# A change to a kernel

A Trainium2 kernel in Tile for eight cores. Each change is traced through the code before it is run; then its result is given, and at the end why.

## The inputs

From the reference program:

~~~python
kernel_name = 'mk_xattn_seq_d2_seqx_r4_65101f'
~~~

The reference program's inputs, by name, type and shape, before any split over the cores:

~~~text
x: bfloat16 [32, 128, 1024]
ctx_4096: bfloat16 [32, 128, 1024]
mask_Bx1x4096_ff1: bfloat16 [32, 1, 1024]
L0_xattn_W_in: bfloat16 [384, 128]
L0_xattn_b_in: bfloat16 [384]
L0_xattn_W_out: bfloat16 [128, 128]
L0_xattn_b_out: bfloat16 [128]
L1_xattn_W1: bfloat16 [6, 6]
L1_xattn_g1: bfloat16 [6]
L1_xattn_b1: bfloat16 [6]
L1_xattn_W2: bfloat16 [3, 6]
L1_xattn_g2: bfloat16 [3]
L1_xattn_b2: bfloat16 [3]
L1_xattn_W3: bfloat16 [1, 3]
L1_xattn_g3: bfloat16 [1]
L1_xattn_b3: bfloat16 [1]
~~~

## The kernel

This version passes the check below. Parts that the changes do not touch are left out, as marked.

~~~python
import numpy as np
from concourse import mybir
DT = mybir.dt
F32, BF16, F16, U16, I32 = DT.float32, DT.bfloat16, DT.float16, DT.uint16, DT.int32
ALU = mybir.AluOpType
ACT = mybir.ActivationFunctionType
AX = mybir.AxisListType
NCORE = 8
NB = 4
C = 128
T = 1024
NT = 8
K = 30
NSEG = 32
EPS = 1e-5
TINY = 1e-20
NEG = -1e9
GROUPS = [list(range(NCORE))]
def input_shard_spec():
    ax = ("core_a", "core_b", "hbm")
    return {
        "x": (ax, None, None),
        "ctx_4096": (ax, None, None),
        "mask_Bx1x4096_ff1": (ax, None, None),
    }
def kernel(tc, ins, outs):
    nc = tc.nc
    V, S, G, PE, SY = nc.vector, nc.scalar, nc.gpsimd, nc.tensor, nc.sync
# ... lines 29 to 34 left out
    for c in range(3):
        sel_np[:, c, :] = (u[None, :] == (16 * (p // 16) + 16)[:, None]) & (p % 16 == c)[:, None]
    nege_np = np.zeros((128, 3, K), np.float32)
    for c in range(3):
# ... lines 39 to 42 left out
    with (
        tc.sbuf_pool(name="const", bufs=1) as cp,
        tc.sbuf_pool(name="keep", bufs=1) as kp,
    ):
        ip_cm = tc.sbuf_pool(name="inp", bufs=1)
        ip = ip_cm.__enter__()
        top = kp.tile([128, NB * NT, 32], F32, name="top")
        h1s = kp.tile([128, 6, NB * 240], F32, name="h1s")
        xTs = kp.tile([128, NB, 32, 128], BF16, name="xTs")
        stf = kp.tile([128, 3, NB, 6], F32, name="stf")
        crs = kp.tile([128, 3, NB], F32, name="crs")
        f3 = kp.tile([128, 3, 240], F32, name="f3")
        xn = kp.tile([128, NB, T], BF16, name="xn")
        mhalf = ip.tile([128, 128], BF16, name="mhalf")
        V.memset(mhalf[:], -0.5)
        ctxb = ip.tile([128, NB, T], BF16, name="ctxb")
        for h in range(2):
            (SY, S)[h].dma_start(out=ctxb[:, 0, h * 512:(h + 1) * 512], in_=ctx_d[0, :, h * 512:(h + 1) * 512])
        table = ip.tile([128, NB, T], BF16, name="table")
        V.memset(table[:], 0.0)
        keys = []
        for i in range(3):
            kt = ip.tile([128, T], I32, name=f"key{i}")
            G.iota(kt[:], [[1, T]], base=0, channel_multiplier=0)
            keys.append(kt)
        constb = cp.tile([128, 128 + 3 * 144 + 3 * K], BF16, name="constb")
        G.dma_start(out=constb[:], in_=const_dram[:, :])
        ident = constb[:, 0:128]
        def sel(c, n):
            o = 128 + c * 144 + 16 - n
            return constb[:, o:o + 128]
        def nege(c):
            o = 128 + 3 * 144 + c * K
            return constb[0:3, o:o + K]
        winb = ip.tile([128, 3, 128], BF16, name="winb")
        SY.dma_start(out=winb[:], in_=ins["L0_xattn_W_in"][:, :].rearrange("(a o) c -> o a c", a=3))
        woutb = ip.tile([128, 128], BF16, name="woutb")
        SY.dma_start(out=woutb[:], in_=ins["L0_xattn_W_out"][:, :])
        brow = ip.tile([1, 512], BF16, name="brow")
        SY.dma_start(out=brow[0:1, 0:384], in_=ins["L0_xattn_b_in"][:].unsqueeze(0))
        SY.dma_start(out=brow[0:1, 384:512], in_=ins["L0_xattn_b_out"][:].unsqueeze(0))
        maskrow = ip.tile([1, NB * T], BF16, name="maskrow")
        SY.dma_start(out=maskrow[:], in_=mask_d[:, :, :].rearrange("b o t -> o (b t)"))
        SY.dma_start(out=ctxb[:, 1, :], in_=ctx_d[1, :, :])
# ... lines 87 to 91 left out
        identf = ip.tile([128, 128], F32, name="identf")
        SY.dma_start(out=identf[:], in_=ident_dram[:, :])
        prm_row = ip.tile([1, 80], BF16, name="prm_row")
        offs = {}
        o = 0
        for nm in ("W1", "g1", "b1", "W2", "g2", "b2", "W3", "g3", "b3"):
# ... lines 98 to 100 left out
            SY.dma_start(out=prm_row[0:1, o:o + n], in_=fl.unsqueeze(0))
            offs[nm] = o
            o += n
        for b in range(2, NB):
            SY.dma_start(out=ctxb[:, b, :], in_=ctx_d[b, :, :])
        ones_f = cp.tile([128, 128], F32, name="ones_f")
        V.memset(ones_f[:], 1.0 / 128.0)
        ones_b = cp.tile([1, 128], BF16, name="ones_b")
        V.memset(ones_b[:], 1.0)
        mhalf_t = cp.tile([128, 1], F32, name="mhalf_t")
        V.memset(mhalf_t[:], -0.5)
        prm = cp.tile([128, 80], F32, name="prm")
        wT = ip.tile([128, 4, 128], BF16, name="wT")
        wpad = ip.tile([128, 2, 2, 128], BF16, name="wpad")
        bcol = ip.tile([128, 5], F32, name="bcol")
        bvb = ip.tile([128, 1], BF16, name="bvb")
        bhl = ip.tile([1, 2, 128], BF16, name="bhl")
        bpad = ip.tile([1, 4, 128], BF16, name="bpad")
        e17 = ip.tile([1, 128], BF16, name="e17")
        maskcol = ip.tile([128, NB * 8], F32, name="maskcol")
        w1p = ip.tile([128, 6, 3], F32, name="w1p")
        rs = ip.tile([128, 6], F32, name="rs")
        wid1 = ip.tile([128, 18, 128], F32, name="wid1")
        wid2 = cp.tile([128, 21, 128], BF16, name="wid2")
        V.memset(wpad[:], 0.0)
        V.memset(bpad[:], 0.0)
# ... lines 127 to 129 left out
        V.tensor_scalar(bp[:, 0:2, :, 0:16], brow[0:1, 0:128].rearrange("p (a j d) -> p a j d", a=2, j=4),
                        0.25, None, op0=ALU.mult)
        V.memset(bp[:, 0:2, :, 17:18], 1.0)
        V.tensor_copy(bp[:, 2:4, :, 0:16], brow[0:1, 128:256].rearrange("p (a j d) -> p a j d", a=2, j=4))
        V.memset(bp[:, 2:4, :, 16:17], 1.0)
        with tc.psum_pool(name="ps0", bufs=2) as pp0:
            pr = pp0.tile([128, 80], F32, name="pr")
            PE.matmul(pr[:, 0:o], ones_b[:], prm_row[:, 0:o], start=True, stop=True)
            V.tensor_copy(prm[:, 0:o], pr[:, 0:o])
            wt = pp0.tile([128, 4, 128], BF16, name="wt")
            for a in range(3):
                PE.transpose(wt[:, a, :], winb[:, a, :], ident)
            PE.transpose(wt[:, 3, :], woutb[:], ident)
            V.tensor_copy(wT[:], wt[:])
            for a in range(2):
# ... lines 145 to 148 left out
            bc = pp0.tile([128, 512], F32, name="bc")
            for a in range(4):
                PE.matmul(bc[:, a:a + 1], bpad[0:1, a, :], ones_b[0:1, 0:1], start=True, stop=True)
            PE.matmul(bc[:, 4:5], brow[0:1, 256:384], ones_b[0:1, 0:1], start=True, stop=True)
            for i in range(NB * 8):
                PE.matmul(bc[:, 8 + i:9 + i], maskrow[0:1, i * 128:(i + 1) * 128], ones_b[0:1, 0:1],
                          start=True, stop=True)
            V.tensor_copy(bcol[:], bc[:, 0:5])
            V.tensor_copy(bvb[:], bc[:, 4:5])
            V.tensor_copy(maskcol[:], bc[:, 8:8 + NB * 8])
            bo = pp0.tile([1, 128], F32, name="bo")
            PE.matmul(bo[:], bvb[:], wT[:, 3, :], start=True, stop=False)
            PE.matmul(bo[:], ones_b[0:1, 0:1], brow[0:1, 384:512], start=False, stop=True)
            V.tensor_copy(bhl[:, 0, :], bo[:])
            V.tensor_tensor(bhl[:, 1, :], bo[:], bhl[:, 0, :], op=ALU.subtract)
        w1v = prm[:, offs["W1"]:offs["W1"] + 36].rearrange("p (j c) -> p j c", j=6)
        V.tensor_reduce(rs[:], w1v[:, :, 3:6], axis=AX.X, op=ALU.add)
        V.tensor_tensor(w1p[:], w1v[:, :, 0:3], w1v[:, :, 3:6], op=ALU.add)
        V.tensor_scalar(rs[:], rs[:], 1.0 / 3.0, None, op0=ALU.mult)
        V.tensor_tensor(w1p[:], w1p[:], rs[:].unsqueeze(2).to_broadcast([128, 6, 3]), op=ALU.subtract)
        V.tensor_scalar(w1p[:, :, 1:3], w1p[:, :, 1:3], 2.0, None, op0=ALU.mult)
        w1f = w1p[:].rearrange("p j c -> p (j c)")
        w1q = ip.tile([128, 6, 6], F32, name="w1q")
        V.tensor_tensor(w1q[:, :, 0:3], w1p[:], w1p[:], op=ALU.mult)
        for i, (c, d) in enumerate(((0, 1), (0, 2), (1, 2))):
            V.scalar_tensor_tensor(w1q[:, :, 3 + i], w1p[:, :, c], 2.0, w1p[:, :, d], op0=ALU.mult, op1=ALU.mult)
        def build_wid1():
            for i in range(18):
                G.tensor_scalar(wid1[:, i, :], identf[:], w1f[:, i:i + 1], None, op0=ALU.mult)
        def build_wid2():
            for i in range(18):
                G.tensor_scalar(wid2[:, i, :], ident, prm[:, offs["W2"] + i:offs["W2"] + i + 1], None, op0=ALU.mult)
            for i in range(3):
                G.tensor_scalar(wid2[:, 18 + i, :], ident, prm[:, offs["W3"] + i:offs["W3"] + i + 1], None,
                                op0=ALU.mult)
        def exchange(nm, mine, n, pool):
            every = pool.tile([128, NCORE, n], F32, name="ev_" + nm)
            with tc.collective(replica_groups=GROUPS, shared_outs=[every[:]], sems=1) as cc:
                (recv,) = cc.sems
                inc = cc.remote_dma_broadcast_einops(every[:], mine, remote_sem=recv, repeat="R p f -> S p R f")
                cc.wait_inc(recv, inc, acquire=[every[:]])
            return every
        def total(nm, every, n, pool):
            tot = pool.tile([128, n], F32, name="tot_" + nm)
            V.tensor_reduce(tot[:], every[:].rearrange("p r f -> p f r"), axis=AX.X, op=ALU.add)
            return tot
        def affine(nm, mean, e2, n, pool, goff, boff):
            var = pool.tile([128, n], F32, name="var_" + nm)
            V.tensor_tensor(var[:], mean, mean, op=ALU.mult)
            V.tensor_tensor(var[:], e2, var[:], op=ALU.subtract)
            V.tensor_scalar(var[:], var[:], 0.0, EPS, op0=ALU.max, op1=ALU.add)
            a = pool.tile([128, n], F32, name="a_" + nm)
            bb = pool.tile([128, n], F32, name="bb_" + nm)
            G.tensor_tensor(a[:], var[:], mhalf_t[:].to_broadcast([128, n]), op=ALU.pow)
            V.tensor_tensor(a[:], a[:], prm[:, goff:goff + n], op=ALU.mult)
            V.tensor_tensor(bb[:], mean, a[:], op=ALU.mult)
            V.tensor_tensor(bb[:], prm[:, boff:boff + n], bb[:], op=ALU.subtract)
            return a, bb
        def bn_coef(nm, mv, n, pool, psp, goff, boff):
            mine = pool.tile([128, 2, n], F32, name="mine_" + nm)
            V.tensor_copy(mine[:, 0, :], mv[:, :, 0])
            V.tensor_tensor(mine[:, 1, :], mv[:, :, 0], mv[:, :, 0], op=ALU.mult)
            V.tensor_tensor(mine[:, 1, :], mine[:, 1, :], mv[:, :, 1], op=ALU.add)
            ps = psp.tile([128, 2 * n], F32, name="bnp")
            PE.matmul(ps[:], ones_f[:], mine[:].rearrange("p a n -> p (a n)"), start=True, stop=True)
            snd = pool.tile([128, 2 * n], F32, name="snd_" + nm)
            V.tensor_scalar(snd[:], ps[:], 1.0 / NCORE, None, op0=ALU.mult)
            tot = total(nm, exchange(nm, snd[:], 2 * n, pool), 2 * n, pool)
            return affine(nm, tot[:, 0:n], tot[:, n:2 * n], n, pool, goff, boff)
        def bn_moments(mom, psp, tag):
            mvf = kp.tile([128, 3, 2], F32, name="mvf")
# ... lines 220 to 226 left out
            ps = psp.tile([128, 9], F32, name=tag)
            PE.matmul(ps[:], ones_f[:], mom[:], start=True, stop=True)
            snd = kp.tile([128, 9], F32, name="snd_1")
            V.tensor_scalar(snd[:], ps[:], 1.0 / NCORE, None, op0=ALU.mult)
            return exchange("b1", snd[:], 9, kp)
        def bn1_finish(every):
            tot = total("b1", every, 9, kp)
            pm = kp.tile([128, 6, 3], F32, name="pm1")
            pe = kp.tile([128, 6, 6], F32, name="pe1")
            mean = kp.tile([128, 6], F32, name="mean1")
            e2 = kp.tile([128, 6], F32, name="e21")
            V.tensor_tensor(pm[:], w1p[:], tot[:, 0:3].unsqueeze(1).to_broadcast([128, 6, 3]), op=ALU.mult)
            V.tensor_tensor(pe[:], w1q[:], tot[:, 3:9].unsqueeze(1).to_broadcast([128, 6, 6]), op=ALU.mult)
            V.tensor_reduce(mean[:], pm[:], axis=AX.X, op=ALU.add)
            V.tensor_reduce(e2[:], pe[:], axis=AX.X, op=ALU.add)
            return affine("b1", mean[:], e2[:], 6, kp, offs["g1"], offs["b1"])
        with (
            tc.sbuf_pool(name="w1", bufs=1) as wp1,
            tc.sbuf_pool(name="w2", bufs=2) as wp,
            tc.sbuf_pool(name="w3", bufs=3) as wp3,
            tc.psum_pool(name="psc", bufs=2) as psc,
            tc.psum_pool(name="psm", bufs=3) as psm,
            tc.psum_pool(name="psa", bufs=3) as psa,
        ):
            sqs, xbs, gts = {}, {}, {}
            def prep(b):
                sq = wp1.tile([128, T], F32, name="sq")
                hi = wp.tile([128, T], BF16, name="sqhi")
                lo = wp.tile([128, T], BF16, name="sqlo")
                S.activation(hi[:], ctxb[:, b, :], ACT.Square)
                S.activation(sq[:], ctxb[:, b, :], ACT.Square)
                (V if b == 0 else G).tensor_tensor(lo[:], sq[:], hi[:], op=ALU.subtract)
                sqs[b] = (hi, lo)
                xb = wp.tile([128, T], BF16, name="xb")
                SY.dma_start(out=xb[:], in_=x_d[b, :, :])
                xbs[b] = xb
            def score(Ti):
                b, t = divmod(Ti, NT)
                hi, lo = sqs[b]
                lhs = ctxb[:, b, t * 128:(t + 1) * 128]
                pss = []
                for h in range(2):
                    ps = psc.tile([128, 512], F32, name="sc")
                    sl = slice(h * 512, (h + 1) * 512)
                    PE.matmul(ps[:], mhalf[:], hi[:, sl], start=True, stop=False)
                    PE.matmul(ps[:], mhalf[:], lo[:, sl], start=False, stop=False)
                    PE.matmul(ps[:], lhs, ctxb[:, b, sl], start=False, stop=True)
                    pss.append(ps)
                return pss
            def make_keys(Ti, pss):
                kh = keys[Ti % 3][:].bitcast(F16)[:, 1::2]
                nb_ = wp3.tile([128, 1], F32, name="nb_")
                m8 = wp3.tile([128, 8], F32, name="m8")
                V.max(m8[:], pss[0][:, 0::4])
                V.tensor_scalar(nb_[:], m8[:, 3:4], -1.0, 2.0 ** -13, op0=ALU.mult, op1=ALU.add)
                for h in range(2):
                    S.activation(kh[:, h * 512:(h + 1) * 512], pss[h][:], ACT.Identity, bias=nb_[:])
            def select(Ti):
                kf = keys[Ti % 3][:].bitcast(F32)
                cand = wp3.tile([128, 264], F32, name="cand")
                cv = cand[:, 8:264].rearrange("p (r s) -> p r s", r=8)
                for j in range(NSEG):
                    V.max(cv[:, :, j], kf[:, j::NSEG])
                V.max(cand[:, 0:8], cand[:, 8 + 96:264])
                cur = cand[:, 0:104]
                for r in range(4):
                    tp = top[:, Ti, 8 * r:8 * r + 8]
                    V.max(tp, cur)
                    if r < 3:
                        V.match_replace(cur, tp, cur, -3.0e38)
            def gather(b, c4):
                if c4 == 0:
                    gts[b] = wp1.tile([128, 4, 960], BF16, name="gt")
                idx = wp.tile([128, 2, K], U16, name="idx")
                T0 = b * NT + 2 * c4
                G.tensor_copy(idx[:], top[:, T0:T0 + 2, :].bitcast(U16)[:, :, 0:2 * K:2])
                G.indirect_copy(
                    gts[b][:, c4, :],
                    table[:, b, :],
                    idx[:].rearrange("p a k -> p (a k)"),
                    i_know_this_is_slow=True)
            def relative(b, planes, p0, p1):
                gv = gts[b][:].rearrange("p c (i n) -> p c i n", n=16)
                for c in range(3):
                    for n in range(16):
                        PE.matmul(planes[c][:, p0 * 60:p1 * 60], sel(c, n), gv[:, p0:p1, :, n], start=(n == 0),
                                  stop=False)
                    for t in range(2 * p0, 2 * p1):
                        PE.matmul(planes[c][:, t * K:(t + 1) * K], ctxb[0:3, b, t * 128:(t + 1) * 128], nege(c),
                                  start=False, stop=(t == 2 * p1 - 1))
            def features(b):
                last = b == NB - 1
                if last:
                    pxy_ = psc.tile([128, 512], F32, name="sc")
                    pz_ = psc.tile([128, 512], F32, name="sc")
                    pxy = pxy_[:, 0:480].rearrange("p (a c) -> p a c", a=2)
                    pz = pz_[:, 0:240]
                else:
                    pxy = psm.tile([128, 2, 240], F32, name="m")[:]
                    pz = psm.tile([128, 240], F32, name="m")[:]
                planes = [pxy[:, 0, :], pxy[:, 1, :], pz]
                if last:
                    relative(b, planes, 0, 3)
                    yield
                    relative(b, planes, 3, 4)
                else:
                    relative(b, planes, 0, 4)
                f1 = lambda nm, k=1, dt=F32: wp1.tile([128, k, 240], dt, name=nm)
                xyz = f1("xyz", 3)
                sqr = f1("sqr", 3)
                S.activation(sqr[:, 0:2, :], pxy, ACT.Square)
                S.activation(sqr[:, 2, :], pz, ACT.Square)
                S.activation(xyz[:, 0:2, :], pxy, ACT.Copy)
                S.activation(xyz[:, 2, :], pz, ACT.Copy)
                s2 = f1("s2", 2)
                G.tensor_tensor(s2[:, 1, :], sqr[:, 0, :], sqr[:, 1, :], op=ALU.add)
                G.tensor_tensor(s2[:, 0, :], s2[:, 1, :], sqr[:, 2, :], op=ALU.add)
                sc = f1("scl", 2)
                G.tensor_scalar(sc[:], s2[:], TINY, None, op0=ALU.max)
                rt = f1("rt", 2)
                if last:
                    S.preload_act_table_set("sqrt_and_others")
                    S.activation(rt[:], sc[:], ACT.Sqrt)
                else:
                    S.preload_act_table_set("natural_log_exp_and_others")
                    S.activation(sc[:], sc[:], ACT.Ln)
                    S.activation(rt[:], sc[:], ACT.Exp, scale=0.5)
                yield
                yz = f1("yz", 2)
                xp = f1("xp")
                V.scalar_tensor_tensor(yz[:, 0, :], s2[:, 0, :], TINY, xyz[:, 2, :], op0=ALU.is_ge, op1=ALU.mult)
                V.scalar_tensor_tensor(yz[:, 1, :], s2[:, 1, :], TINY, xyz[:, 1, :], op0=ALU.is_ge, op1=ALU.mult)
                V.scalar_tensor_tensor(xp[:, 0, :], s2[:, 1, :], TINY, xyz[:, 0, :], op0=ALU.is_ge, op1=ALU.mult)
                ax = f1("ax")
                S.activation(ax[:], xp[:], ACT.Abs)
                den = f1("sqr", 3)
                G.tensor_tensor(den[:, 0, :], rt[:, 0, :], rt[:, 1, :], op=ALU.add)
                G.tensor_tensor(den[:, 1, :], rt[:, 1, :], ax[:, 0, :], op=ALU.add)
                rd = f1("scl", 2)
                if last:
                    V.reciprocal(rd[:], den[:, 0:2, :])
                else:
                    S.activation(rd[:], den[:, 0:2, :], ACT.Ln)
                    S.activation(rd[:], rd[:], ACT.Exp, scale=-1.0)
                aa = f1("aa", 2)
                (V if last else G).tensor_tensor(aa[:], yz[:], rd[:], op=ALU.mult)
                S.activation(aa[:], aa[:], ACT.Arctan)
                ge = f1("ge", 1, DT.int32)
                V.tensor_scalar(ge[:], xp[:], 0.0, None, op0=ALU.is_ge)
                hs = f1("hs")
                V.tensor_scalar(hs[:, 0, :], yz[:, 1, :], 0.0, 0.5, op0=ALU.is_ge, op1=ALU.subtract)
                yield
                ph = f1("ax")
                V.scalar_tensor_tensor(ph[:, 0, :], hs[:, 0, :], float(np.pi), aa[:, 1, :], op0=ALU.mult,
                                       op1=ALU.subtract)
                V.copy_predicated(ph[:, 0, :], ge[:, 0, :], aa[:, 1, :])
                fp = [rt[:, 0, :], aa[:, 0, :], ph[:, 0, :]]
                for c in range(3):
                    V.bn_stats(stf[:, c, b, :], fp[c])
                for i, (c, d) in enumerate(((0, 1), (0, 2), (1, 2))):
                    V.scalar_tensor_tensor(xyz[:, i, :], fp[c], 1.0, fp[d], op0=ALU.mult, op1=ALU.mult,
                                           accum_out=crs[:, i, b:b + 1])
                if last:
                    for c in range(3):
                        G.tensor_copy(f3[:, c, :], fp[c])
                    return
                yield
                yield from layer1(b, fp)
            def layer1(b, fp):
                for jj in range(3):
                    if jj and b < NB - 1:
                        yield
                    hp = psm.tile([128, 2, 240], F32, name="m")
                    for j2 in range(2):
                        for c in range(3):
                            PE.matmul(hp[:, j2, :], wid1[:, (2 * jj + j2) * 3 + c, :], fp[c],
                                      start=(c == 0), stop=(c == 2))
                    S.activation(h1s[:, 2 * jj:2 * jj + 2, b * 240:(b + 1) * 240], hp[:], ACT.Copy)
            def attention(b):
                zs = wp1.tile([128, T], F32, name="zs")
                zst = wp.tile([128, 2, 6], F32, name="zst")
                nrow = wp1.tile([1, T], BF16, name="nrow")
                G.tensor_scalar(nrow[:], maskrow[0:1, b * T:(b + 1) * T], 0.0, NEG, op0=ALU.is_le, op1=ALU.mult)
                for hf in range(2):
                    tok = slice(hf * 512, (hf + 1) * 512)
                    gl = slice(b * T + hf * 512, b * T + hf * 512 + 512)
                    cx = ctxb[:, b, tok]
                    qT = wp1.tile([128, 2, 512], BF16, name="qT")
                    kT = wp1.tile([128, 2, 512], BF16, name="kT")
                    q2T = wp1.tile([128, 2, 512], BF16, name="q2T")
                    for g in range(2):
                        ps = psm.tile([128, 512], F32, name="m")
                        PE.matmul(ps[:], wpad[:, 0, g, :], cx, start=True, stop=True)
                        S.activation(qT[:, g, :], ps[:], ACT.Identity, bias=bcol[:, g:g + 1])
                        ps = psm.tile([128, 512], F32, name="m")
                        PE.matmul(ps[:], wpad[:, 1, g, :], cx, start=True, stop=False)
                        PE.matmul(ps[:], e17[:], nrow[0:1, tok], start=False, stop=True)
                        S.activation(kT[:, g, :], ps[:], ACT.Identity, bias=bcol[:, 2 + g:3 + g])
                    va = wp.tile([128, 4, 8, 17], BF16, name="va")
                    ps = psm.tile([128, 4, 128], F32, name="m")
                    for pr_ in range(4):
                        PE.matmul(ps[:, pr_, :], ctxb[:, b, hf * 512 + pr_ * 128:hf * 512 + (pr_ + 1) * 128],
                                  wT[:, 2, :], start=True, stop=True)
                    S.activation(va[:, :, :, 0:16], ps[:].rearrange("p a (h d) -> p a h d", h=8), ACT.Copy)
                    G.memset(va[:, :, :, 16:17], 1.0)
                    nm = wp1.tile([128, 4, 2, 128], BF16, name="nm")
                    G.memset(nm[:], 0.0)
                    def tiles(lhs, rhs, j):
                        dst = psa.tile([128, 4, 2, 64], F32, name="att")
                        r = slice(32 * j, 32 * j + 32)
                        for pr_ in range(4):
                            for g in range(2):
                                for c2 in range(2):
                                    cs = slice(pr_ * 128 + c2 * 64, pr_ * 128 + c2 * 64 + 64)
                                    PE.matmul(dst[64 * c2:64 * c2 + 64, pr_, g, :], lhs[r, g, cs], rhs[r, g, cs],
                                              start=True, stop=True, tile_position=(32 * j, 64 * c2))
                        return dst
                    early = [tiles(qT, kT, j) for j in range(3)]
                    yield
                    for j in range(4):
                        V.tensor_reduce(nm[:, :, :, 32 * j + 16], early[j][:], axis=AX.X, op=ALU.max, negate=True)
                        if j == 0:
                            early.append(tiles(qT, kT, 3))
                    for g in range(2):
                        ps = psm.tile([128, 512], F32, name="m")
                        PE.matmul(ps[:], wpad[:, 0, g, :], cx, start=True, stop=False)
                        for pr_ in range(4):
                            PE.matmul(ps[:, pr_ * 128:(pr_ + 1) * 128], nm[:, pr_, g, :], ident,
                                      start=False, stop=(pr_ == 3))
                        S.activation(q2T[:, g, :], ps[:], ACT.Identity, bias=bcol[:, g:g + 1])
                    yield
                    pT = wp1.tile([128, 4, 4, 2, 64], BF16, name="pT")
# ... lines 459 to 461 left out
                    on = wp.tile([128, 4, 8, 16], BF16, name="on")
                    obs = []
                    for p2 in range(2):
                        ob = psm.tile([128, 2, 8, 17], F32, name="m")
# ... lines 466 to 474 left out
                    for p2 in range(2):
                        ob = obs[p2]
                        rc = wp.tile([128, 2, 8, 1], F32, name="rc")
# ... lines 478 to 484 left out
                    op_ = psm.tile([128, 512], BF16, name="m")
# ... lines 486 to 488 left out
                    oT = wp.tile([128, 512], BF16, name="oT")
                    S.activation(oT[:], op_[:], ACT.Copy)
                    zp = psm.tile([128, 512], F32, name="m")
                    PE.matmul(zp[:], wT[:, 3, :], oT[:], start=True, stop=False)
                    PE.matmul(zp[:], bhl[0:1, 0, :], maskrow[0:1, gl], start=False, stop=False)
                    PE.matmul(zp[:], bhl[0:1, 1, :], maskrow[0:1, gl], start=False, stop=False)
                    PE.matmul(zp[:], ident, xbs[b][:, tok], start=False, stop=True)
                    S.activation(zs[:, tok], zp[:], ACT.Copy)
                    yield
                    V.bn_stats(zst[:, hf, :], zs[:, tok])
                mv = wp.tile([128, 2], F32, name="mv")
                V.bn_aggr(mv[:], zst[:])
                ve = wp.tile([128, 1], F32, name="ve")
                rstd = wp.tile([128, 1], F32, name="rstd")
                nmr = wp.tile([128, 1], F32, name="nmr")
                G.tensor_scalar(ve[:], mv[:, 1:2], EPS, None, op0=ALU.add)
                G.tensor_tensor(rstd[:], ve[:], mhalf_t[:], op=ALU.pow)
                G.tensor_tensor(nmr[:], mv[:, 0:1], rstd[:], op=ALU.mult)
                G.tensor_scalar(nmr[:], nmr[:], -1.0, None, op0=ALU.mult)
                S.activation(xn[:, b, :], zs[:], ACT.Identity, bias=nmr[:], scale=rstd[:])
                yield
                for h4 in range(8):
                    ps = psm.tile([128, 4, 128], F32, name="m")
                    for hh in range(4):
                        h = h4 * 4 + hh
                        for q in range(4):
                            PE.matmul(ps[32 * q:32 * q + 32, hh, :], xn[:, b, h::32], ident,
                                      start=True, stop=True, tile_position=(0, 32 * q))
                    S.activation(xTs[:, b, h4 * 4:h4 * 4 + 4, :], ps[:], ACT.Copy)
            prep(0)
            make_keys(0, score(0))
            make_keys(1, score(1))
            att = []
            feat = []
            for Ti in range(NB * NT):
                b, t = divmod(Ti, NT)
                if t == 0:
                    att.append(attention(b))
                if t == 4 and b + 1 < NB:
                    prep(b + 1)
                pss = score(Ti + 2) if Ti + 2 < NB * NT else None
                select(Ti)
                tc.no_sync_barrier()
                if pss is not None:
                    make_keys(Ti + 2, pss)
                if t % 2 == 1:
                    gather(b, t // 2)
                if Ti == 2:
                    build_wid1()
                if Ti == 4:
                    build_wid2()
                if Ti == NB * NT - 1:
                    break
                if Ti == NB * NT - 2:
                    fl = features(NB - 1)
                    next(fl)
# ... lines 545 to 551 left out
            for _ in fl:
                pass
            mom = kp.tile([128, 9], F32, name="mom")
            send1 = bn_moments(mom, psm, "m")
            for gen in att:
                for _ in gen:
                    pass
            for _ in layer1(NB - 1, [f3[:, c, :] for c in range(3)]):
                pass
            a1, c1 = bn1_finish(send1)
        ip_cm.__exit__(None, None, None)
        COLS = NB * 240
        NCOL = NB * 256
        NQ, QC = 4, 64
        with (
            tc.sbuf_pool(name="p2", bufs=1) as q1,
        ):
            attp = q1.tile([128, NCOL], BF16, name="attp")
            ki = top[:].rearrange("p t k -> p (t k)").bitcast(I32)
            codes = {}
            bds = [q1.tile([128, 128, QC], BF16, name=f"bd{i}") for i in range(3)]
# ... lines 573 to 575 left out
            def onehot_hi(b, pool):
                cb = slice(b * 256, (b + 1) * 256)
                ci = pool.tile([128, 256], I32, name="ci")
                cbf = pool.tile([128, 256], BF16, name="cbf")
                cpp = pool.tile([128, 256], BF16, name="cpp")
                ohhi = pool.tile([128, 32, 256], BF16, name="ohhi")
                V.tensor_scalar(ci[:], ki[:, cb], 5, 31, op0=ALU.logical_shift_right, op1=ALU.bitwise_and)
                V.tensor_copy(cbf[:], ci[:])
                V.transpose(cpp[:], cbf[:])
                for j in range(32):
                    V.tensor_scalar(ohhi[:, j, :], cpp[:], float(j), None, op0=ALU.is_equal)
                return ohhi
            def onehot_lo(b):
                cb = slice(b * 256, (b + 1) * 256)
                ci = q1.tile([128, 256], I32, name="ci_l")
                cbf = q1.tile([128, 256], BF16, name="cbf_l")
                cpp = q1.tile([128, 256], BF16, name="cpp_l")
                ohlo = q1.tile([128, NQ, 32, QC], BF16, name="ohlo")
# ... lines 594 to 599 left out
                return ohlo
            def spread(ohlo, qt):
                bd = bds[nbd[0] % 3]
                nbd[0] += 1
                for q in range(4):
                    r = slice(32 * q, 32 * q + 32)
                    (SY if q % 2 == 0 else G).dma_start(out=bd[r, r, :], in_=ohlo[r, qt, :, :])
                return bd
            with tc.sbuf_pool(name="mlp", bufs=1) as mp, tc.sbuf_pool(name="mlp2", bufs=2) as mp2, \
                    tc.psum_pool(name="psb", bufs=1) as pb:
                g1 = mp.tile([128, 6, COLS], BF16, name="g1")
# ... lines 611 to 613 left out
                st2 = mp.tile([128, 3, 2, 6], F32, name="st2")
                h2 = [[pb.tile([128, 480], F32, name=f"h2_{i}_{s}") for s in range(2)] for i in range(3)]
# ... lines 616 to 622 left out
                mv2 = mp.tile([128, 3, 2], F32, name="mv2")
# ... lines 624 to 626 left out
                g2 = mp.tile([128, 3, COLS], BF16, name="g2")
# ... lines 628 to 632 left out
                st3 = mp.tile([128, 1, 2, 6], F32, name="st3")
# ... lines 634 to 641 left out
                mv3 = mp.tile([128, 1, 2], F32, name="mv3")
                V.bn_aggr(mv3[:, 0, :], st3[:, 0])
                a3, c3_ = bn_coef("b3", mv3, 1, mp, pb, offs["g3"], offs["b3"])
                for b in range(NB):
                    lg = mp2.tile([128, NT, K], F32, name="lg")
# ... lines 647 to 649 left out
                    mx = mp2.tile([128, NT], F32, name="mx")
# ... lines 651 to 653 left out
                    sm = mp2.tile([128, NT], F32, name="sm")
                    V.tensor_reduce(sm[:], lg[:], axis=AX.X, op=ALU.add)
                    V.reciprocal(sm[:], sm[:])
                    attb = mp2.tile([128, NT, 32], BF16, name="attb")
# ... lines 658 to 671 left out
            ):
                rcvs = [fp_.tile([128, NCORE * T // 2], BF16, name=f"rcv{i}") for i in range(2)]
                every_d = nc.dram_tensor("every_dram", [NB - 1, NCORE, C, T], BF16)
                nout = [0]
                def agg(b, t0, nt):
                    cs = slice(t0 * 8, (t0 + nt) * 8)
                    xq = xn[:, b, :].rearrange("p (t q g j) -> p j t g q", t=NT, q=4, g=8)
                    ag = [pag.tile([128, 256], F32, name=f"ag{j}") for j in range(4)]
# ... lines 680 to 710 left out
                for b in range(NB):
# ... lines 712 to 717 left out
                    for qt in range(NQ):
                        bd = bd0[qt] if b == 0 and qt < 3 else spread(ohlo, qt)
                        for i in range(4):
                            ps = pat.tile([128, 4, 4, 32], F32, name="atp")
# ... lines 722 to 737 left out
~~~

## The check

Each version is built for the chip and then run in the instruction-level simulator with its race detector on. The run must end, and the outputs must be finite and agree with the reference within bounds. A version can fail by a data race, a semaphore race, a deadlock, NaN or inf, wrong values, a read of memory that it has not written, or a refusal by the build. The simulator fills memory that was never written with NaN and refuses most reads of bytes that still belong to an earlier tile. Tile gives a tile its slot at its first write; tiles of one tag take their slots in the order in which the code first writes them, while other ready work may be reordered; a deadlock over slots is found when the kernel is built.

## Change 1, to the kernel above

~~~diff
--- before.py
+++ after.py
@@ -51,7 +51,6 @@
         xTs = kp.tile([128, NB, 32, 128], BF16, name="xTs")
         stf = kp.tile([128, 3, NB, 6], F32, name="stf")
         crs = kp.tile([128, 3, NB], F32, name="crs")
-        f3 = kp.tile([128, 3, 240], F32, name="f3")
         xn = kp.tile([128, NB, T], BF16, name="xn")
         mhalf = ip.tile([128, 128], BF16, name="mhalf")
         V.memset(mhalf[:], -0.5)
@@ -120,7 +119,7 @@
         maskcol = ip.tile([128, NB * 8], F32, name="maskcol")
         w1p = ip.tile([128, 6, 3], F32, name="w1p")
         rs = ip.tile([128, 6], F32, name="rs")
-        wid1 = ip.tile([128, 18, 128], F32, name="wid1")
+        wid1 = [ip.tile([128, 6, 128], F32 if c == 0 else F16, name=f"wid1_{c}") for c in range(3)]
         wid2 = cp.tile([128, 21, 128], BF16, name="wid2")
         V.memset(wpad[:], 0.0)
         V.memset(bpad[:], 0.0)
@@ -167,14 +166,14 @@
         V.tensor_scalar(rs[:], rs[:], 1.0 / 3.0, None, op0=ALU.mult)
         V.tensor_tensor(w1p[:], w1p[:], rs[:].unsqueeze(2).to_broadcast([128, 6, 3]), op=ALU.subtract)
         V.tensor_scalar(w1p[:, :, 1:3], w1p[:, :, 1:3], 2.0, None, op0=ALU.mult)
-        w1f = w1p[:].rearrange("p j c -> p (j c)")
         w1q = ip.tile([128, 6, 6], F32, name="w1q")
         V.tensor_tensor(w1q[:, :, 0:3], w1p[:], w1p[:], op=ALU.mult)
         for i, (c, d) in enumerate(((0, 1), (0, 2), (1, 2))):
             V.scalar_tensor_tensor(w1q[:, :, 3 + i], w1p[:, :, c], 2.0, w1p[:, :, d], op0=ALU.mult, op1=ALU.mult)
         def build_wid1():
-            for i in range(18):
-                G.tensor_scalar(wid1[:, i, :], identf[:], w1f[:, i:i + 1], None, op0=ALU.mult)
+            for c in range(3):
+                for j in range(6):
+                    G.tensor_scalar(wid1[c][:, j, :], identf[:], w1p[:, j, c:c + 1], None, op0=ALU.mult)
         def build_wid2():
             for i in range(18):
                 G.tensor_scalar(wid2[:, i, :], ident, prm[:, offs["W2"] + i:offs["W2"] + i + 1], None, op0=ALU.mult)
@@ -249,27 +248,51 @@
             tc.psum_pool(name="psa", bufs=3) as psa,
         ):
             sqs, xbs, gts = {}, {}, {}
+            wsel = wp1.tile([96, 128], BF16, name="wsel")
+            V.memset(wsel[:], 0.0)
+            for i in range(3):
+                V.memset(wsel[32 * i:32 * i + 1, :], 1.0)
+            nm = wp1.tile([128, 4, 2, 128], BF16, name="nm")
+            V.memset(nm[:], 0.0)
+            vas = [wp1.tile([128, 4, 8, 17], BF16, name=f"va{i}") for i in range(2)]
+            for va in vas:
+                V.memset(va[:, :, :, 16:17], 1.0)
             def prep(b):
                 sq = wp1.tile([128, T], F32, name="sq")
-                hi = wp.tile([128, T], BF16, name="sqhi")
-                lo = wp.tile([128, T], BF16, name="sqlo")
+                hi = wp1.tile([128, T], BF16, name="sqhi")
+                lo = wp1.tile([128, T], BF16, name="sqlo")
                 S.activation(hi[:], ctxb[:, b, :], ACT.Square)
                 S.activation(sq[:], ctxb[:, b, :], ACT.Square)
                 (V if b == 0 else G).tensor_tensor(lo[:], sq[:], hi[:], op=ALU.subtract)
-                sqs[b] = (hi, lo)
                 xb = wp.tile([128, T], BF16, name="xb")
                 SY.dma_start(out=xb[:], in_=x_d[b, :, :])
                 xbs[b] = xb
+                if b == 0:
+                    sqs[b] = [(mhalf[:], hi), (mhalf[:], lo)]
+                    return
+                parts = wp.tile([96, T], BF16, name="parts")
+                nsq = wp1.tile([128, T], F32, name="sq")
+                for h in range(2):
+                    sl = slice(h * 512, (h + 1) * 512)
+                    ps = psm.tile([128, 512], F32, name="m")
+                    PE.matmul(ps[:], mhalf[:], hi[:, sl], start=True, stop=False)
+                    PE.matmul(ps[:], mhalf[:], lo[:, sl], start=False, stop=True)
+                    S.activation(parts[:, sl], ps[0:96, :], ACT.Copy)
+                    S.activation(nsq[0:96, sl], ps[0:96, :], ACT.Copy)
+                for i in (1, 2):
+                    r = slice(0, 96 - 32 * i)
+                    G.tensor_tensor(nsq[r, :], nsq[r, :], parts[r, :], op=ALU.subtract)
+                    S.activation(parts[r, :], nsq[r, :], ACT.Copy)
+                sqs[b] = [(wsel[:], parts)]
             def score(Ti):
                 b, t = divmod(Ti, NT)
-                hi, lo = sqs[b]
                 lhs = ctxb[:, b, t * 128:(t + 1) * 128]
                 pss = []
                 for h in range(2):
                     ps = psc.tile([128, 512], F32, name="sc")
                     sl = slice(h * 512, (h + 1) * 512)
-                    PE.matmul(ps[:], mhalf[:], hi[:, sl], start=True, stop=False)
-                    PE.matmul(ps[:], mhalf[:], lo[:, sl], start=False, stop=False)
+                    for i, (w, rows) in enumerate(sqs[b]):
+                        PE.matmul(ps[:], w, rows[:, sl], start=(i == 0), stop=False)
                     PE.matmul(ps[:], lhs, ctxb[:, b, sl], start=False, stop=True)
                     pss.append(ps)
                 return pss
@@ -305,39 +328,39 @@
                     table[:, b, :],
                     idx[:].rearrange("p a k -> p (a k)"),
                     i_know_this_is_slow=True)
-            def relative(b, planes, p0, p1):
+            def relative(b, c, plane, p0, p1):
                 gv = gts[b][:].rearrange("p c (i n) -> p c i n", n=16)
-                for c in range(3):
-                    for n in range(16):
-                        PE.matmul(planes[c][:, p0 * 60:p1 * 60], sel(c, n), gv[:, p0:p1, :, n], start=(n == 0),
-                                  stop=False)
-                    for t in range(2 * p0, 2 * p1):
-                        PE.matmul(planes[c][:, t * K:(t + 1) * K], ctxb[0:3, b, t * 128:(t + 1) * 128], nege(c),
-                                  start=False, stop=(t == 2 * p1 - 1))
+                for n in range(16):
+                    PE.matmul(plane[:, p0 * 60:p1 * 60], sel(c, n), gv[:, p0:p1, :, n], start=(n == 0), stop=False)
+                for t in range(2 * p0, 2 * p1):
+                    PE.matmul(plane[:, t * K:(t + 1) * K], ctxb[0:3, b, t * 128:(t + 1) * 128], nege(c),
+                              start=False, stop=(t == 2 * p1 - 1))
             def features(b):
                 last = b == NB - 1
-                if last:
-                    pxy_ = psc.tile([128, 512], F32, name="sc")
-                    pz_ = psc.tile([128, 512], F32, name="sc")
-                    pxy = pxy_[:, 0:480].rearrange("p (a c) -> p a c", a=2)
-                    pz = pz_[:, 0:240]
-                else:
-                    pxy = psm.tile([128, 2, 240], F32, name="m")[:]
-                    pz = psm.tile([128, 240], F32, name="m")[:]
-                planes = [pxy[:, 0, :], pxy[:, 1, :], pz]
-                if last:
-                    relative(b, planes, 0, 3)
-                    yield
-                    relative(b, planes, 3, 4)
-                else:
-                    relative(b, planes, 0, 4)
                 f1 = lambda nm, k=1, dt=F32: wp1.tile([128, k, 240], dt, name=nm)
                 xyz = f1("xyz", 3)
                 sqr = f1("sqr", 3)
-                S.activation(sqr[:, 0:2, :], pxy, ACT.Square)
-                S.activation(sqr[:, 2, :], pz, ACT.Square)
-                S.activation(xyz[:, 0:2, :], pxy, ACT.Copy)
-                S.activation(xyz[:, 2, :], pz, ACT.Copy)
+                def take(c, plane):
+                    S.activation(sqr[:, c, :], plane, ACT.Square)
+                    S.activation(xyz[:, c, :], plane, ACT.Copy)
+                if last:
+                    pa = psc.tile([128, 512], F32, name="sc")
+                    pb_ = psc.tile([128, 512], F32, name="sc")
+                    planes = [pa[:, 0:240], pa[:, 240:480], pb_[:, 0:240]]
+                    for c in range(3):
+                        relative(b, c, planes[c], 0, 3)
+                    yield
+                    for c in range(3):
+                        relative(b, c, planes[c], 3, 4)
+                    for c in range(3):
+                        take(c, planes[c])
+                else:
+                    for c in range(3):
+                        pl = psm.tile([128, 240], F32, name="m")
+                        relative(b, c, pl[:], 0, 4)
+                        take(c, pl[:])
+                        if c:
+                            yield
                 s2 = f1("s2", 2)
                 G.tensor_tensor(s2[:, 1, :], sqr[:, 0, :], sqr[:, 1, :], op=ALU.add)
                 G.tensor_tensor(s2[:, 0, :], s2[:, 1, :], sqr[:, 2, :], op=ALU.add)
@@ -351,7 +374,7 @@
                     S.preload_act_table_set("natural_log_exp_and_others")
                     S.activation(sc[:], sc[:], ACT.Ln)
                     S.activation(rt[:], sc[:], ACT.Exp, scale=0.5)
-                yield
+                    yield
                 yz = f1("yz", 2)
                 xp = f1("xp")
                 V.scalar_tensor_tensor(yz[:, 0, :], s2[:, 0, :], TINY, xyz[:, 2, :], op0=ALU.is_ge, op1=ALU.mult)
@@ -368,15 +391,16 @@
                 else:
                     S.activation(rd[:], den[:, 0:2, :], ACT.Ln)
                     S.activation(rd[:], rd[:], ACT.Exp, scale=-1.0)
-                aa = f1("aa", 2)
-                (V if last else G).tensor_tensor(aa[:], yz[:], rd[:], op=ALU.mult)
-                S.activation(aa[:], aa[:], ACT.Arctan)
+                aa = f1("aa", 2, F16)
+                (V if last else G).tensor_tensor(rd[:], yz[:], rd[:], op=ALU.mult)
+                S.activation(aa[:], rd[:], ACT.Arctan)
                 ge = f1("ge", 1, DT.int32)
                 V.tensor_scalar(ge[:], xp[:], 0.0, None, op0=ALU.is_ge)
                 hs = f1("hs")
                 V.tensor_scalar(hs[:, 0, :], yz[:, 1, :], 0.0, 0.5, op0=ALU.is_ge, op1=ALU.subtract)
-                yield
-                ph = f1("ax")
+                if not last:
+                    yield
+                ph = f1("ph", 1, F16)
                 V.scalar_tensor_tensor(ph[:, 0, :], hs[:, 0, :], float(np.pi), aa[:, 1, :], op0=ALU.mult,
                                        op1=ALU.subtract)
                 V.copy_predicated(ph[:, 0, :], ge[:, 0, :], aa[:, 1, :])
@@ -387,19 +411,18 @@
                     V.scalar_tensor_tensor(xyz[:, i, :], fp[c], 1.0, fp[d], op0=ALU.mult, op1=ALU.mult,
                                            accum_out=crs[:, i, b:b + 1])
                 if last:
-                    for c in range(3):
-                        G.tensor_copy(f3[:, c, :], fp[c])
+                    f3.extend(fp)
                     return
                 yield
-                yield from layer1(b, fp)
+                if b == 0:
+                    yield
+                layer1(b, fp)
             def layer1(b, fp):
                 for jj in range(3):
-                    if jj and b < NB - 1:
-                        yield
                     hp = psm.tile([128, 2, 240], F32, name="m")
                     for j2 in range(2):
                         for c in range(3):
-                            PE.matmul(hp[:, j2, :], wid1[:, (2 * jj + j2) * 3 + c, :], fp[c],
+                            PE.matmul(hp[:, j2, :], wid1[c][:, 2 * jj + j2, :], fp[c],
                                       start=(c == 0), stop=(c == 2))
                     S.activation(h1s[:, 2 * jj:2 * jj + 2, b * 240:(b + 1) * 240], hp[:], ACT.Copy)
             def attention(b):
@@ -422,15 +445,12 @@
                         PE.matmul(ps[:], wpad[:, 1, g, :], cx, start=True, stop=False)
                         PE.matmul(ps[:], e17[:], nrow[0:1, tok], start=False, stop=True)
                         S.activation(kT[:, g, :], ps[:], ACT.Identity, bias=bcol[:, 2 + g:3 + g])
-                    va = wp.tile([128, 4, 8, 17], BF16, name="va")
+                    va = vas[hf]
                     ps = psm.tile([128, 4, 128], F32, name="m")
                     for pr_ in range(4):
                         PE.matmul(ps[:, pr_, :], ctxb[:, b, hf * 512 + pr_ * 128:hf * 512 + (pr_ + 1) * 128],
                                   wT[:, 2, :], start=True, stop=True)
                     S.activation(va[:, :, :, 0:16], ps[:].rearrange("p a (h d) -> p a h d", h=8), ACT.Copy)
-                    G.memset(va[:, :, :, 16:17], 1.0)
-                    nm = wp1.tile([128, 4, 2, 128], BF16, name="nm")
-                    G.memset(nm[:], 0.0)
                     def tiles(lhs, rhs, j):
                         dst = psa.tile([128, 4, 2, 64], F32, name="att")
                         r = slice(32 * j, 32 * j + 32)
@@ -507,25 +527,29 @@
                 G.tensor_scalar(nmr[:], nmr[:], -1.0, None, op0=ALU.mult)
                 S.activation(xn[:, b, :], zs[:], ACT.Identity, bias=nmr[:], scale=rstd[:])
                 yield
-                for h4 in range(8):
+                xs = wp.tile([128, 8, 128], BF16, name="xs")
+                for h4 in range(2):
                     ps = psm.tile([128, 4, 128], F32, name="m")
                     for hh in range(4):
-                        h = h4 * 4 + hh
                         for q in range(4):
-                            PE.matmul(ps[32 * q:32 * q + 32, hh, :], xn[:, b, h::32], ident,
+                            l = q * 8 + h4 * 4 + hh
+                            PE.matmul(ps[32 * q:32 * q + 32, hh, :], xn[:, b, l::32], ident,
                                       start=True, stop=True, tile_position=(0, 32 * q))
-                    S.activation(xTs[:, b, h4 * 4:h4 * 4 + 4, :], ps[:], ACT.Copy)
+                    S.activation(xs[:, h4 * 4:h4 * 4 + 4, :], ps[:], ACT.Copy)
+                for q in range(4):
+                    for j in range(4):
+                        SY.dma_start(out=xTs[32 * j:32 * j + 32, b, q * 8:q * 8 + 8, :],
+                                     in_=xs[32 * q:32 * q + 32, :, :])
             prep(0)
             make_keys(0, score(0))
             make_keys(1, score(1))
             att = []
             feat = []
+            f3 = []
             for Ti in range(NB * NT):
                 b, t = divmod(Ti, NT)
                 if t == 0:
                     att.append(attention(b))
-                if t == 4 and b + 1 < NB:
-                    prep(b + 1)
                 pss = score(Ti + 2) if Ti + 2 < NB * NT else None
                 select(Ti)
                 tc.no_sync_barrier()
@@ -535,8 +559,10 @@
                     gather(b, t // 2)
                 if Ti == 2:
                     build_wid1()
-                if Ti == 4:
+                if Ti == 5:
                     build_wid2()
+                if t == 3 and b + 1 < NB:
+                    prep(b + 1)
                 if Ti == NB * NT - 1:
                     break
                 if Ti == NB * NT - 2:
@@ -556,8 +582,7 @@
             for gen in att:
                 for _ in gen:
                     pass
-            for _ in layer1(NB - 1, [f3[:, c, :] for c in range(3)]):
-                pass
+            layer1(NB - 1, f3)
             a1, c1 = bn1_finish(send1)
         ip_cm.__exit__(None, None, None)
         COLS = NB * 240
~~~

### Trace

1. Hunks in order.
- `f3` leaves `kp`. It becomes a Python list.
- `wid1` becomes three `ip` tiles [128,6,128], F32 for c=0 and F16 for c=1,2. `build_wid1` follows.
- New `wp1` tiles `wsel` [96,128], `nm`, `va0` and `va1` are filled once by `V.memset`.
- `prep`: `sqhi` and `sqlo` move from `wp` (bufs=2) to `wp1` (bufs=1). For b>0 there are `parts` (wp), a second `sq`, and PSUM tag `m`. `score` iterates over `sqs[b]`.
- `relative` and `features`: one plane at a time, with changed yields. `aa` and `ph` are F16, and `ph` has its own tag.
- `layer1` is a plain function using `wid1[c]`.
- `attention`: `va` and `nm` are reused. The `xTs` fill goes through `xs` and 16 DMAs.
- Main loop: `prep(b + 1)` runs at the end of t==3, and `build_wid2` at Ti 5.

2. `wid1`. Does each matmul pair equal dtypes? `fp = [rt, aa, ph]` is F32, F16, F16, and `wid1[0..2]` is F32, F16, F16, so they match. The old index (2jj+j2)*3+c selected w1f column j*3+c; the new one reads `w1p[:, j, c:c+1]`, the same number. GpSimd reads and writes SBUF only. F16 rounding is about 2^-11 relative, and `g1` is BF16 later, so the loss is small.

3. `wsel` and `parts`. The memsets start at partitions 0, 32 and 64, one row each. Every row of `ps` holds -0.5 times the column's sum of squares. After the copies, parts[0:96]=bf16(ps). At i=1, r=0:64: nsq -= parts, parts=bf16(rest). At i=2, r=0:32: the same again. Rows 64, 32 and 0 therefore hold the first, second and third pieces, and `wsel` adds exactly those. All 96 rows are written before the read, so no NaN meets a zero weight. The value is close to full fp32.

4. `sq` in `prep(1)`. `nsq` takes the one `sq` slot after `lo` is made by `tensor_tensor(lo, sq, hi)`. That op comes earlier in the same call, so this closes.

5. `parts` has two slots. parts(3) is written at Ti=19, and parts(1) is last read by score(15) at Ti=13. That closes.

6. `sqhi` and `sqlo` with one slot each. Who still reads hi(0) when hi(1) is written? For b=0, `sqs[b] = [(mhalf[:], hi), (mhalf[:], lo)]; return` keeps both tiles alive for every `score` of batch 0, Ti 0 to 7. The loop by hand:
- Ti=0: score(2). Ti=1: score(3). Ti=2: score(4).
- Ti=3: score(5), select(3), barrier, make_keys(5), gather(0,1), then prep(1), whose first line is `S.activation(hi[:], ctxb[:, 1, :], ACT.Square)`.
- Ti=4: score(6) reads hi(0) and lo(0). select(4), barrier, make_keys(6).
- Ti=5: score(7) reads hi(0) and lo(0).

The old `sqhi` had two slots, so hi(1) took the second. Now hi(1) needs the release of hi(0), which depends on all its accessors, score(7) included.

7. Can the scheduler get round that by moving score(6) and score(7) ahead of hi(1)? score(7) lies behind the `tc.no_sync_barrier()` of Ti=4. prep(1) lies before that barrier, including its PE matmuls `PE.matmul(ps[:], mhalf[:], hi[:, sl], ...)`. If the barrier keeps earlier instructions ahead of later ones in scheduled order, even per engine only, then PE prep(1) precedes PE score(7). PE prep(1) needs hi(1), hi(1) needs the slot of hi(0), and that slot needs score(7): a cycle. If the barrier were only a hint, hi(1) would slide behind score(7) and still be ready for score(8) at Ti=6. The Trainium skill does not say what this call does; its name and its place between `select` and `make_keys` suggest an ordering barrier without semaphores.

8. Does the same hold for later batches? hi(1) and lo(1) are read only inside prep(1), so prep(2) at Ti=11 finds them free. Only the b=0 special case is exposed.

9. `features`. In the last batch, planes 0 and 1 share bank `pa`. Each (c, range) group runs to its stop before the next start. By the Trainium skill's PSUM page a start clears the bank's bits and not its data, and columns 180 to 240 form a fresh group, so finished sums survive. next(fl) at Ti=30 uses gather blocks 0 to 2, the last issued at Ti=29. Block 3 is issued at Ti=31, before the remaining run of `fl`. For other batches each `pl` is evacuated by `take` at once, within three `m` slots. The lines that advance `feat` are left out. The single `gt` slot is read by plane c=2 one step later than before, and its timing against the next gather cannot be fixed here.

10. F16 `aa` and `ph`. `S.activation(aa[:], rd[:], ACT.Arctan)` reads F32 `rd`, which `tensor_tensor(rd[:], yz[:], rd[:])` wrote elementwise in place. `copy_predicated` moves F16 to F16 under an int32 mask, and its SBUF inputs start at the same partition. `accum_out` stays F32. The `f3` list keeps rt, aa and ph of the last batch. No later `features` writes these tags, and `wp1` is still open at `layer1(NB - 1, f3)`.

11. `nm` and `va`. Each half rewrites columns 32j+16 for all pr and g. The other columns stay 0 from the one memset. `va[..., 16]` stays 1.0, and the Copy writes only 0:16. The middle attention lines are left out; the printed reads agree with this.

12. `xTs`. xs[32q+i, s] is token l+32i with l=8q+s. The DMAs send it to partitions 32j+i, slot 8q+s, for j=0..3. That is the old layout xTs[32j+i, h]. All 4*4 blocks of [32,8,128] are covered, and dim 0 alone steps partitions.

13. Space. `wid1` loses 3072 B and `f3` 2880 B; `sqhi` and `sqlo` lose 4096 B; `parts` adds 4096 B and `xs` 4096 B; the small tiles nearly cancel. There is no growth.

14. Weighing. Values, layout, dtypes and space hold. The one conflict is the single slot of `sqhi` and `sqlo`: hi(1) is written at Ti=3, hi(0) is read by score(7) at Ti=5, and a scheduling barrier at Ti=4 stands between. With an ordering barrier the slot cycle is certain on every schedule and would be found at build time. The doubt left is the strength of that barrier. The forecast is a deadlock over slots.

Verdict before the run: it deadlocks (chance of passing: 37 in 100).

### Result

The version deadlocked.

~~~text
concourse.bass_interp.DeadlockException: Deadlock detected!
Tile sqhi_827 (needed by I-829, InstActivation from kernel.py::264) is waiting for a slot of tag 'sqhi' (without tag= or offset=, a tile's tag is its name) of pool 'w1' (bufs=1); all of that tag's slots are held by sqhi_286.
If the tiles on a line above must be live at the same time, raise bufs= for their tag or give some of them another tag.
Core 0, ins I-831, InstTensorTensor from kernel.py::266 deadlocked waiting for instruction I-829, InstActivation from kernel.py::264 to complete in instruction I-831
Core 0, ins I-837, InstMatmult from kernel.py::278 deadlocked waiting for instruction I-829, InstActivation from kernel.py::264 to complete in instruction I-837
Core 0, ins I-838, InstMatmult from kernel.py::279 deadlocked waiting for instruction I-831, InstTensorTensor from kernel.py::266 to complete in instruction I-838
Core 0, ins I-838, InstMatmult from kernel.py::279 deadlocked waiting for instruction I-837, InstMatmult from kernel.py::278 to start in instruction I-838
Core 0, ins I-839, InstActivation from kernel.py::280 deadlocked waiting for instruction I-838, InstMatmult from kernel.py::279 to complete in instruction I-839
Core 0, ins I-840, InstActivation from kernel.py::281 deadlocked waiting for instruction I-838, InstMatmult from kernel.py::279 to complete in instruction I-840
Core 0, ins I-840, InstActivation from kernel.py::281 deadlocked waiting for instruction I-839, InstActivation from kernel.py::280 to start in instruction I-840
Core 0, ins I-842, InstMatmult from kernel.py::278 deadlocked waiting for instruction I-829, InstActivation from kernel.py::264 to complete in instruction I-842
Core 0, ins I-842, InstMatmult from kernel.py::278 deadlocked waiting for instruction I-837, InstMatmult from kernel.py::278 to start in instruction I-842
Core 0, ins I-843, InstMatmult from kernel.py::279 deadlocked waiting for instruction I-831, InstTensorTen
~~~

## Trying a fix

Steps 6 and 7 hold: `sqhi_827`, first written by I-829, is hi(1); `sqhi_286` is hi(0), still owed to score(7) at Ti=5. `prep(b + 1)` must follow score(7) yet precede score(8); moving it to t == 5 supplies that order for `sqlo` too, without restoring slots.

~~~diff
--- before.py
+++ after.py
@@ -562,5 +562,5 @@
                 if Ti == 5:
                     build_wid2()
-                if t == 3 and b + 1 < NB:
+                if t == 5 and b + 1 < NB:
                     prep(b + 1)
                 if Ti == NB * NT - 1:
~~~

prep(1) now follows score(7), in the same stretch, and precedes score(8) at Ti=6, so all readers of hi(0) and lo(0) come before the slot's next write. No bytes are added. Later calls also leave earlier `xb` and `parts` tiles more time to retire. The remaining risks are the unprinted advances of `feat` and `att`, which may expose a conflict over `gt` or tag `m`, and the new F16 precision; these weigh less than the closed cycle. Chance of passing: 74 in 100.

The patched version passed the check.

The pass confirms that one slot each for `sqhi` and `sqlo` suffices when `prep(1)` comes after score(7). The two are not in the same stretch, as the try says: at Ti=5 `tc.no_sync_barrier()` stands between score(7) and `prep(1)`, and it keeps the order that the slot needs. It cures the fault for the check; the patched version was not run on a chip. It gives up the early `prep`, now later than in the starting kernel, for batches 2 and 3 as well, where step 8 saw no conflict. Giving both tags two slots again would take back the 4096 B that the change saved on them.

## Why change 1 failed

The deciding rule is Tile's: the release of a tile depends on all its accessors, so its slot is freed only after the last of them. The check's slot description and the message agree with it but do not state it. In the starting kernel `sqhi` and `sqlo` came from `wp` with bufs=2, so an early `prep(1)` had a free slot.

On a chip. The build stops while the instructions are being ordered, so no program exists and nothing reaches a chip.

The trace in hindsight. Steps 6 and 7 decided it. Step 7 rested partly on a guess that `tc.no_sync_barrier()` orders instructions. The deadlock makes that likely, and the alternative of hi(1) sliding behind score(7) did not happen. The pass of the patched version fits step 8, since `prep(2)` and `prep(3)` still use the single slots. The recounted bytes of step 13 (3072, 2880, 4096, 4096, 4096) hold. For the simulator, and with `prep` at t==5, the pass also settles the doubt of step 9 about `gt` and the unseen lines that advance `feat`, that of step 11 about the middle of `attention`, and the F16 precision of steps 2 and 10.

To carry over. When a change cuts a tag from two slots to one, find the last read of the old tile on every branch, the special first batch included, and check that nothing, such as a scheduling barrier or a data dependency, puts the next tile's first write, or work that needs that write, ahead of this read.
